# A change to a kernel

A Trainium2 kernel in raw Bass. Each change is traced through the code before it is run; then its result is given, and at the end why.

## The inputs

From the reference program:

~~~python
kernel_name = 'mk_decoder_preln_d1_seqx_r4_6c532a'
~~~

The reference program's inputs, by name, type and shape:

~~~text
x: float32 [16, 128, 512]
ctx_2048: float32 [16, 128, 512]
L0_attn_w_qkv: float32 [512, 1536]
L0_attn_w_proj: float32 [512, 512]
L0_xattn_w: float32 [512]
L0_xattn_u: float32 [512]
L0_ffn_Wg: float32 [8, 512]
L0_ffn_W1: float32 [8, 352, 512]
L0_ffn_W2: float32 [8, 352, 512]
L0_ffn_W3: float32 [8, 512, 352]
~~~

## The kernel

This version passes the check below. Parts that the changes do not touch are left out, as marked.

~~~python
from contextlib import ExitStack
import concourse.bass as bass
from concourse import mybir
F32 = mybir.dt.float32
F32R = mybir.dt.float32r
U32 = mybir.dt.uint32
I32 = mybir.dt.int32
ALU = mybir.AluOpType
ACT = mybir.ActivationFunctionType
AX_X = mybir.AxisListType.X
P = 128
D = 512
KD = D // P
H = 16
HD = D // H
HB = P // HD
# ... lines 17 to 19 left out
E = 8
FH = 352
KF = 3
W12 = KD * 2 * FH
WE = W12 + KF * D
# ... lines 25 to 37 stand in the diff
            return stack.enter_context(nc.sbuf_tensor(name, shape, dt))
# ... lines 39 to 42 left out
        t0 = ps("t0", [P, D])
        vp = ps("vp", [P, D])
        qk_ps = ps("qk_ps", [P, 2, D])
        att = ps("att", [P, HB, D])
# ... lines 47 to 53 left out
        wexp = wbig[:].rearrange("p (b s n) -> p b s n", b=2, s=2)
        wraw = sb("wraw", [P, WE])
# ... lines 56 to 58 left out
        at = {}
        off = 0
        for name, width in CONSTS:
            at[name] = cst[:, off:off + width]
            off += width
# ... lines 64 to 78 stand in the diff
        ln1 = sb("ln1", [P, B])
# ... lines 80 to 85 left out
        kA = sb("kA", [P, KD, P])
        nb = sb("nb", [P, H])
        rinv = sb("rinv", [P, D])
        o_sb = sb("o_sb", [P, D])
# ... lines 90 to 121 left out
        gap_w = scratch[:, 7168:7680]
# ... lines 123 to 135 stand in the diff
        wq_in = [sem(f"wq_in{k}") for k in range(KD)]
        wlo_ok = [sem("wlo_even"), sem("wlo_odd")]
        wv_in = sem("wv_in")
# ... lines 139 to 144 stand in the diff
                def at(stage, work):
                    if 0 <= i - stage < B:
                        work(i - stage)
                body(i, at)
# ... lines 149 to 156 left out
        def split_next(eng, k):
            code = eng.value_load(tab[0:1, 1, bass.ds(k - 2, 1)], min_val=8, max_val=8 * E + 7)
            for half in range(2):
                with eng.If((code >> half) & 1 == 1):
# ... lines 161 to 166 left out
                    for q in (2 * half, 2 * half + 1):
                        a = q * WQ
                        hi = wexp[:, bass.ds(other, 1), 0, a:a + WQ].rearrange("p o n -> p (o n)")
                        lo = wexp[:, bass.ds(other, 1), 1, a:a + WQ].rearrange("p o n -> p (o n)")
                        if eng is nc.scalar:
                            nc.scalar.activation(hi, wraw[:, a:a + WQ], ACT.Copy).then_inc(s["whi_ok"], 1)
# ... lines 173 to 182 stand in the diff
            for d in shape:
                n *= d
            a = scratch[:, pos[0]:pos[0] + n]
            pos[0] += n
            if len(shape) == 1:
# ... lines 188 to 207 stand in the diff
                pool.wait_ge(s["rd_ok"], c + 1)
                pool.wait_ge(s["num_ok"], c + 1)
                wait_prev(pool, s["yT_ps"], c)
                nc.gpsimd.tensor_tensor(yT[:], num[:], rden[:], ALU.mult).then_inc(s["y_ok"], 1)
# ... lines 212 to 216 left out
            def add_ctx(u):
                pool.wait_ge(s["kn_ok"], u + 1)
                pool.wait_ge(s["vrow_in"], 16 * (u + 1))
                nc.gpsimd.tensor_tensor(xres[:, u, :], xres[:, u, :], ctx_rows[:], ALU.add).then_inc(s["xc_ok"], 1)
            def rope_q(t):
                pool.wait_ge(s["ropeq_a"], t + 1)
                pool.wait_ge(s["ropeq_b"], 2 * t + 2)
                nc.gpsimd.tensor_tensor(qk[:, 0, :], qk[:, 0, :], rot[:, 0, :], ALU.add).then_inc(s["q_ok"], 1)
            def rope_k(t):
# ... lines 226 to 231 stand in the diff
            def body(i, at):
                at(2, split_o)
# ... lines 234 to 243 stand in the diff
            nc.gpsimd.memset(holdp[:], 0.0).then_inc(s["held"], 1)
            pool.wait_ge(s["held"], 1)
            def gather():
                nc.gpsimd.indirect_dma_start(xn[:], None, x3_dram, bass.IndirectOffsetOnAxis(ap=idg[:], axis=0)).then_inc(s["m_xg"], 16)
            pool.wait_ge(s["m_idg"], 1)
# ... lines 249 to 275 left out
        def _(sp):
# ... lines 277 to 282 left out
            def x_group(g):
                a, b = groups[g]
                sp.dma_start(xres[:, a:b, :], xv[:, a:b, :]).then_inc(x_in[g], 16)
            x_group(1)
            sp.dma_start(wproj_raw, w_proj.rearrange("(k p) n -> p k n", p=P)).then_inc(wp_in, 16)
            sp.dma_start(wg_sb[:], wgT).then_inc(s["wg_in"], 16)
# ... lines 289 to 294 stand in the diff
            def load_expert(e):
                for half in range(2):
                    if e > 0:
                        sp.wait_ge(wlo_ok[0], 2 * (e - 1) + half + 1)
                        sp.wait_ge(wlo_ok[1], 2 * (e - 1) + half + 1)
                    a = 2 * half * WQ
                    sp.dma_start(wraw[:, a:a + 2 * WQ], w_moe[e][:, a:a + 2 * WQ]).then_inc(wraw_in[half], 16)
# ... lines 302 to 314 left out
            def body(i, at):
# ... lines 316 to 319 left out
                if i == B:
                    sp.wait_ge(s["qT_ps"], B)
# ... lines 322 to 328 stand in the diff
        @block.tensor
        def _(pe):
            def three(dst, k, hi, lo, w_hi, w_lo, first, last):
# ... lines 332 to 334 left out
            def turn(dst, src):
                for k in range(KD):
                    mm = pe.transpose(dst[:, k * P:(k + 1) * P], src[:, k * P:(k + 1) * P], idm)
                return mm
            def project(dst, hi, lo, w_hi, w_lo, a):
                for k in range(KD):
                    mm = three(dst, k, hi, lo, w_hi[:, k, a:a + D], w_lo[:, k, a:a + D], k == 0, k == KD - 1)
# ... lines 342 to 344 left out
            def take_t0(release):
                if t0_next:
                    pe.wait_ge(s[t0_next[-1]], t0_next.count(t0_next[-1]))
                t0_next.append(release)
            def take_vp(release):
# ... lines 350 to 356 stand in the diff
                turn(t0[:], xn).then_inc(s["xnT_ps"], 1)
            def proj_q(t):
# ... lines 359 to 361 left out
                for k in range(KD):
                    if t == 0:
                        pe.wait_ge(s["wsplit_dve"], k + 1)
                    mm = three(qk_ps[:, 0, :], k, xnT_hi, xnT_lo, wqkv_hi[:, k, 0:D], wqkv_lo[:, k, 0:D], k == 0, k == KD - 1)
                mm.then_inc(s["q_ps"], 1)
            def proj_k(t, half):
                if half == 0:
                    wait_prev(pe, s["kA_ok"], t)
                for k in (2 * half, 2 * half + 1):
                    mm = three(qk_ps[:, 1, :], k, xnT_hi, xnT_lo, wqkv_hi[:, k, D:2 * D], wqkv_lo[:, k, D:2 * D], k == 0, k == KD - 1)
# ... lines 372 to 384 left out
            def score(t):
                pe.wait_ge(s["qT_ok"], t + 1)
                pe.wait_ge(s["kA_ok"], t + 1)
# ... lines 388 to 393 stand in the diff
                        mm = pe.matmul(att[:, r, c * P:(c + 1) * P], qT[rows, c, :], kA[rows, c, :], start=True, stop=True)
                        if c == KD - 1:
                            mm.then_inc(s["s_ps"], 1)
                scored.append(t)
            def turn_prob(t, r):
                pe.wait_ge(s["exp_ok"], 4 * t + r + 1)
                for c in range(KD):
                    mm = pe.transpose(att[:, r, c * P:(c + 1) * P], prob[:, KD * r + c, :], idm)
                mm.then_inc(s["pt_ps"], 1)
            def pv(t, r):
                for c in range(KD):
                    mm = pe.matmul(att[HD * c:HD * c + HD, 0, r * P:(r + 1) * P], vh[:, HB * c + r, :],
                                   probT[:, KD * r + c, :], start=True, stop=True)
                mm.then_inc(s["pv_ps"], 1)
            def sums(t, r):
                for c in range(KD):
                    mm = pe.matmul(att[HD * c:HD * c + HD, 1, r * P:(r + 1) * P], at_ones,
# ... lines 411 to 429 left out
            def turn_kn(u):
                pe.wait_ge(s["kn_ok"], u + 1)
                take_t0("kT_ok")
                turn(t0[:], kn).then_inc(s["knT_ps"], 1)
            def turn_y(c):
                pe.wait_ge(s["y_ok"], c + 1)
                take_t0("x2_ok")
                turn(t0[:], yT).then_inc(s["yT_ps"], 1)
            def turn_x3(e):
# ... lines 439 to 450 stand in the diff
                gated.append(e)
            at_ones = at["ones"][:, 0:HD]
            def body(i, at):
# ... lines 454 to 470 left out
                at(1, lambda t: values_at(t, 3))
# ... lines 472 to 490 stand in the diff
                    code = pe.value_load(tab[0:1, 0, bass.ds(k - 1, 1)], min_val=2, max_val=2 * E + 3)
# ... lines 492 to 494 left out
                if M2:
                    pe.wait_ge(s["m_h"], k - 1)
                    wait_prev(pe, s["m_hlo"], k - 2)
                    for f in range(KF):
                        n = min(P, FH - f * P)
                        mm = pe.transpose(vp[0:n, f * P:(f + 1) * P], hsb[:, f * P:f * P + n], idm)
# ... lines 501 to 505 left out
                if M1:
# ... lines 507 to 510 left out
                    for g in range(2):
                        for f in range(KD):
# ... lines 513 to 515 left out
                            mm = three(qk_ps[:, g, 0:FH], f, xnT_hi, xnT_lo, w_hi, w_lo, f == 0, f == KD - 1)
# ... lines 517 to 529 left out
        def _(act):
# ... lines 531 to 614 left out
            def take_x3(e):
                act.wait_ge(s["x3T_ps"], e + 1)
                wait_prev(act, s["sc_ps"], e)
                nc.scalar.activation(x3T, t0[:], ACT.Copy).then_inc(s["x3T_ok"], 1)
            def invert_den(c):
                act.wait_ge(s["den_ok"], c + 1)
                wait_prev(act, s["y_ok"], c)
# ... lines 622 to 627 stand in the diff
                    act.wait_ge(wraw_in[q // 2], 16)
                    nc.scalar.activation(wexp[:, 0, 0, q * WQ:(q + 1) * WQ], wraw[:, q * WQ:(q + 1) * WQ],
                                         ACT.Copy).then_inc(s["whi_ok"], 1)
            def body(i, at):
# ... lines 632 to 635 left out
                at(2, lambda t: exps(t, 1))
                at(4, decays)
                at(2, lambda t: exps(t, 2))
                at(5, rstd_3)
                at(2, lambda t: take_prob(t, 0))
                at(2, lambda t: exps(t, 3))
                at(2, lambda t: take_prob(t, 1))
                at(1, take_q)
# ... lines 644 to 646 left out
                at(2, lambda t: take_prob(t, 3))
# ... lines 648 to 653 stand in the diff
                    split_qkv()
# ... lines 655 to 661 left out
                if i == B + 2:
# ... lines 663 to 671 stand in the diff
                    act.wait_ge(s["m_hT"], k - 1)
                    wait_prev(act, s["m_y"], k - 2)
                    nc.scalar.activation(oT_hi[:, 0:KF, :].rearrange("p k n -> p (k n)"), vp[:, 0:KF * P],
# ... lines 675 to 686 left out
        def _(dve):
# ... lines 688 to 696 left out
            def rest(n, lo, raw, hi):
                dve.wait_ge(s["wsplit_act"], n)
                v.tensor_tensor(lo, raw, hi.bitcast(F32), ALU.subtract).then_inc(s["wsplit_dve"], 1)
            stats(0)
# ... lines 701 to 713 stand in the diff
                                AX_X, ALU.max, negate=True).then_inc(s["nb_ok"], 1)
            def rope_cos(t, w, ready, done):
                dve.wait_ge(s[ready], t + 1)
                cosb = cos_sb[w].rearrange("p (o d) -> p o d", o=1).broadcast_to([P, H, HD])
                v.tensor_tensor(rot[:, w, :].rearrange("p (h d) -> p h d", h=H), qk_ps[:, w, :].rearrange("p (h d) -> p h d", h=H),
                                cosb, ALU.mult).then_inc(s[done], 1)
# ... lines 720 to 752 left out
            def tables():
                dve.wait_ge(s["w_tab_in"], 16)
# ... lines 755 to 760 stand in the diff
            def scan_max(c):
                dve.wait_ge(s["kT_ok"], c + 1)
                v.tensor_tensor_scan(omax[:, 1:], wtab[:].rearrange("p k n -> p (k n)"), kT[:], 0.0, ALU.add, ALU.max).then_inc(s["om_ok"], 1)
# ... lines 764 to 804 left out
            def norm_3(e):
                dve.wait_ge(s["rs3"], e + 1)
                wait_prev(dve, s["x3_out"], 16 * e)
                wait_prev(dve, s["x3T_ps"], e)
# ... lines 809 to 820 stand in the diff
                    rest(k + 1, wqkv_lo[:, k, 0:2 * D], wqkv_raw[:, k, 0:2 * D], wqkv_hi[:, k, 0:2 * D])
# ... lines 822 to 824 left out
                rest(KD + 1, wqkv_lo[:, :, 2 * D:], wqkv_raw[:, :, 2 * D:], wqkv_hi[:, :, 2 * D:])
# ... lines 826 to 831 stand in the diff
# ... lines 832 to 835 left out
# ... lines 836 to 866 stand in the diff
# ... lines 867 to 871 left out
            schedule(body, 5)
            nstep = [0]
            def then(ins):
# ... lines 875 to 962 stand in the diff
            then(v.tensor_tensor(half2[:, 1:NS], prev[:, 0:NS - 1], prev[:, 1:NS], ALU.is_gt))
            then(v.tensor_tensor(more, prev[:, 0:NS], prev[:, 1:NS + 1], ALU.mult))
            then(v.tensor_tensor(half2, half2, more, ALU.add))
# ... lines 966 to 973 left out
            then(v.tensor_scalar(own, es, 2.0, 2.0, ALU.mult, ALU.add))
            then(v.tensor_tensor(tab[:, 0, 1:NS], odd[:, 0:NS - 1], own[:, 1:NS], ALU.add))
            v.tensor_scalar(nslot[:, 0:1], last[:, E - 1:E], -3.0, None, ALU.add)
# ... lines 977 to 984 stand in the diff
                                    oT_hi[:, 0:KF, :].rearrange("p k n -> p (k n)").bitcast(F32), ALU.subtract).then_inc(s["m_hlo"], 1)
                    split_next(nc.vector, k)
                if M1:
                    dve.wait_ge(s["m_silu"], k)
                    wait_prev(dve, s["m_hT"], k - 1)
                    v.tensor_tensor(hsb[:, 0:FH], qk_ps[:, 1, 0:FH], gsb, ALU.mult).then_inc(s["m_h"], 1)
                if X:
                    dve.wait_ge(s["m_xhi"], k + 1)
                    v.tensor_tensor(xnT_lo[:].rearrange("p k n -> p (k n)"), t0[:],
# ... lines 994 to 1005 stand in the diff
    import concourse.bacc as bacc
    from concourse.bass_utils import run_bass_kernel_spmd
    f32 = np.float32
    T, DM, HW = 128, 512, 32
    a = {n: np.ascontiguousarray(v) for n, v in inputs.items()}
    NB = a["x"].shape[0]
    freqs = (1.0 / f32(10000.0) ** (np.arange(0, HW, 2, dtype=f32) / f32(HW))).astype(f32)
    angle = np.outer(np.arange(T, dtype=f32), freqs).astype(f32)
    sin = np.repeat(np.sin(angle), 2, axis=-1)
    sin[:, 0::2] *= -1
    NE, FF, KB = a["L0_ffn_W1"].shape[0], a["L0_ffn_W1"].shape[1], DM // 128
# ... lines 1017 to 1020 left out
    w3 = moe[:, :, 2 * KB * FF:].reshape(NE, 128, 3, DM)
    for k in range(3):
        n = min(128, FF - 128 * k)
# ... lines 1024 to 1034 stand in the diff
        "ctxT": np.ascontiguousarray(a["ctx_2048"].reshape(NB, T, KB, 128).transpose(0, 3, 2, 1)),
        "w_qkv": a["L0_attn_w_qkv"], "w_proj": np.ascontiguousarray(a["L0_attn_w_proj"].reshape(KB, HB, HW, DM).transpose(1, 0, 2, 3).reshape(DM, DM)),
        "ctx": a["ctx_2048"].reshape(NB * T, DM),
# ... lines 1038 to 1049 stand in the diff
~~~

## The check

Each version is built for the chip and then run in the instruction-level simulator with its race detector on. The run must end, and the outputs must be finite and agree with the reference within bounds. A version can fail by a data race, a semaphore race, a deadlock, NaN or inf, wrong values, a read of memory that it has not written, or a refusal by the build. The simulator fills memory that was never written with NaN and refuses most reads of bytes that still belong to an earlier tile.

## Change 1, to the kernel above

~~~diff
--- before.py
+++ after.py
@@ -25,13 +25,13 @@
 NS = 40
 WQ = WE // 4
 SCALE = float(HD) ** -0.5
-CONSTS = [("ident", P), ("cosq", HD), ("sinq", HD), ("cos", HD), ("sin", HD), ("iota", P), ("tri", P), ("ones", P), ("mask", P),
-          ("thr", 15), ("tok", 32), ("spare", 1)]
+CONSTS = [("ident", P), ("cosq", HD), ("sinq", HD), ("cos", HD), ("sin", HD), ("iota", NS), ("tri", P), ("ones", P), ("thr", 128),
+          ("base", 8), ("entry", 64)]
 def wait_prev(eng, sem, n):
     if isinstance(n, int) and n <= 0:
         return
     eng.wait_ge(sem, n)
-def decoder(nc, x, ctxT, w_qkv, w_proj, ctx, wkv_wu, wgT, w_moe, consts, x3_dram, out):
+def decoder(nc, x, ctxT, w_qkv, w_proj, ctx, wkv_wu, wgT, w_moe, table, consts, x3_dram, slots_dram, out):
     B = x.shape[0] // P
     with ExitStack() as stack:
         def sb(name, shape, dt=F32):
@@ -64,15 +64,25 @@
         idm = at["ident"]
         cos_sb, sin_sb = (at["cosq"], at["cos"]), (at["sinq"], at["sin"])
         wg_sb = sb("wg_sb", [P, KD, E])
-        sc_all = sb("sc_all", [P, B, E])
-        ids_sb = sb("ids_sb", [P, NS + 1], U32)
-        w_sb = sb("w_sb", [P, NS])
-        tab = sb("tab", [P, 2, NS], I32)
+        sc4 = sb("sc4", [P, 4, E])
+        top8 = sb("top8", [P, 4, 8])
+        idx8 = sb("idx8", [P, 4, 8], U32)
+        idxf = sb("idxf", [P, 4, 2])
+        oh = sb("oh", [P, 4, 2, E])
+        picked = sb("picked", [P, 4, E])
+        before = sb("before", [P, 2, 4, E])
+        place = sb("place", [P, 4, 2, E])
+        row_i = sb("row_i", [P, 4, 2], I32)
+        col_i = sb("col_i", [P, 4, 2], I32)
+        dest = sb("dest", [P, 2 * B], U32)
+        ds4 = sb("ds4", [P, 4])
+        e4 = sb("e4", [P, 4])
+        den4 = sb("den4", [P, 4])
+        tab = sb("tab", [P, 3, NS], I32)
         nslot = sb("nslot", [P, 1], I32)
         idg = sb("idg", [P, 1], U32)
         ids_out = sb("ids_out", [P, 1], U32)
         holdp = sb("holdp", [P, 3])
-        phi = sb("phi", [P, 2 * B], F32R)
         wu_in = sb("wu_in", [P, 2, KD])
         mv1 = sb("mv1", [P, B, 2])
         bst = sb("bst", [P, B, 6])
@@ -123,13 +133,16 @@
         x3T = scratch[:, 7680:8192]
         hsb = qT[:].rearrange("p k n -> p (k n)")[:, 0:KF * P]
         gsb = kT[:, 0:FH]
+        entry = at["entry"].rearrange("p (b a v) -> p b a v", a=2, v=2)
+        tokens = kA[:].rearrange("p k n -> p (k n)")[:, 0:2 * P].rearrange("p (c v) -> p c v", v=2)
         names = """const_in w_tab_in wg_in stats1 mean1 lnv1 rstd1_ok xn_ok xnT_ps xhi xlo q_ps k_ps v_ps
         ropeq_a ropek_a ropeq_b ropek_b q_ok k_ok v_ok qT_ps kA_ps qT_ok kA_ok zero_ok s_ps
         nb_ok exp_ok pt_ps pt_ok pv_ps sum_ps lns_ok rinv_ok o_ok ohi olo proj_ps x1_ok st2 mv2_ok
         ln2 rs2 kn_ok knT_ps kT_ok vT_in vrow_in xc_ok om_ok gap_ok gw_ok over_ok decay_ok ratio_ok ev_ok p_ok q_scan
         den_ok qv_ok num_ok lnd rd_ok y_ok yT_ps x2_ok st3 mv3_ok ln3 rs3 x3_ok x3_out tab_ok wsplit_act wsplit_dve
-        whi_ok x2_out spare_out x3T_ps x3T_ok sc_ps sc_ok top_ok oh_ok
-        ds_ok e12_ok rk_ps one_ok rows_ok val_ok last_ok inv_ps tab_set step m_idg m_xg m_xT m_xhi m_xlo m_gu m_silu m_h m_hT
+        whi_ok x2_out spare_out x3T_ps x3T_ok sc_ps sc_ok top_ok idx_ok idxf_ok oh_ok
+        picked_ok run_ok ds_ok e12_ok den12_ok wt_ok rk_ps place_ok row_ok col_ok dest_ok table_in entry_out tokens_in
+        tot_ps tab_set step m_idg m_xg m_xT m_xhi m_xlo m_gu m_silu m_h m_hT
         m_hhi m_hlo m_y m_yok m_sc held held_x held_y""".split()
         s = {n: sem(n) for n in names}
         x_in = [sem(f"x_in{g}") for g in range(4)]
@@ -139,6 +152,8 @@
         wp_in = sem("wp_in")
         wraw_in = [sem("wraw_in0"), sem("wraw_in1")]
         groups = [(0, 1), (1, 4), (4, 10), (10, B)]
+        picks = [(0, 4), (4, 8), (8, 12), (12, 14), (14, 15), (15, B)]
+        pick_of = {e: g for g, (a, b) in enumerate(picks) for e in range(a, b)}
         block = stack.enter_context(nc.Block())
         def schedule(body, last):
             for i in range(B + last):
@@ -173,10 +188,11 @@
                         elif q % 2 == (eng is nc.gpsimd):
                             eng.wait_ge(s["whi_ok"], 4 * nxt + q + 1)
                             eng.tensor_tensor(lo, wraw[:, a:a + WQ], hi.bitcast(F32), ALU.subtract).then_inc(wlo_ok[q % 2], 1)
-        CH = 8
-        sort = wexp[:, 1].rearrange("p s n -> p (s n)")
-        sel_p = sort[:, 0:2 * B * P].rearrange("p (a n) -> p a n", n=P)
-        sel_v = sort[:, 2 * B * P:2 * B * (P + 3 * NS)].rearrange("p (a v n) -> p a v n", v=3, n=NS)
+        def first_rest(eng, quarters):
+            for q in quarters:
+                eng.wait_ge(s["whi_ok"], q + 1)
+                eng.tensor_tensor(wexp[:, 0, 1, q * WQ:(q + 1) * WQ], wraw[:, q * WQ:(q + 1) * WQ],
+                                  wexp[:, 0, 0, q * WQ:(q + 1) * WQ].bitcast(F32), ALU.subtract).then_inc(wlo_ok[q % 2], 1)
         pos = [0]
         def tmp(*shape):
             n = 1
@@ -188,20 +204,6 @@
                 return a
             names = "abcd"[:len(shape)]
             return a.rearrange(f"p ({' '.join(names)}) -> p {' '.join(names)}", **dict(zip(names, shape)))
-        top8, idx8 = tmp(B, 8), tmp(B, 8).bitcast(U32)
-        ds12, e12 = tmp(B), tmp(B)
-        idxf, oh = tmp(2, B), tmp(2, B, E)
-        picked3 = tmp(B, E)
-        picked = picked3.rearrange("p b e -> p (b e)")
-        vals = tmp(2 * B, 3)
-        divf, one_s = tmp(2 * B), tmp(2 * B, NS)
-        NJ = 2 * B // CH
-        def values(eng, j, done):
-            at_j = slice(j * CH, (j + 1) * CH)
-            eng.wait_ge(s["one_ok"], j + 1)
-            eng.tensor_tensor(sel_v[:, at_j], one_s[:, at_j].rearrange("p a (o n) -> p a o n", o=1).broadcast_to([P, CH, 3, NS]),
-                              vals[:, at_j].rearrange("p a (v o) -> p a v o", o=1).broadcast_to([P, CH, 3, NS]),
-                              ALU.mult).then_inc(s[done], 1)
         @block.gpsimd
         def _(pool):
             def y_rows(c):
@@ -226,6 +228,17 @@
                 pool.wait_ge(s["ropek_a"], t + 1)
                 pool.wait_ge(s["ropek_b"], 2 * t + 2)
                 nc.gpsimd.tensor_tensor(qk[:, 1, :], qk[:, 1, :], rot[:, 1, :], ALU.add).then_inc(s["k_ok"], 1)
+            def enter(e):
+                g = pick_of[e]
+                if e == 0:
+                    pool.wait_ge(s["table_in"], 16)
+                pool.wait_ge(s["dest_ok"], g + 1)
+                pool.wait_ge(s["wt_ok"], 2 * g + 2)
+                for k in range(2):
+                    nc.gpsimd.indirect_dma_start(slots_dram, bass.IndirectOffsetOnAxis(ap=dest[:, 2 * e + k:2 * e + k + 1], axis=0),
+                                                 entry[:, e, k, :], None).then_inc(s["entry_out"], 16)
+            enter_first = {9: 0, 10: 2, 13: 4, 14: 6, 17: 8, 18: 10}
+            enter_second = {9: 1, 10: 3, 13: 5, 14: 7, 17: 9, 18: 11}
             nc.gpsimd.memset(omax[:], 0.0)
             nc.gpsimd.memset(pq[:], 0.0)
             nc.gpsimd.memset(o_sb[:], 0.0).then_inc(s["zero_ok"], 1)
@@ -234,10 +247,15 @@
                 at(3, add_ctx)
                 at(0, rope_q)
                 at(0, rope_k)
+                if i in enter_first:
+                    enter(enter_first[i])
                 at(3, y_rows)
+                if i in enter_second:
+                    enter(enter_second[i])
             schedule(body, 3)
-            for j in range(NJ - 1):
-                values(pool, j, "val_ok")
+            first_rest(pool, (1, 3))
+            for e in range(12, B):
+                enter(e)
             pool.wait_ge(s["x3_out"], 16 * B)
             pool.wait_ge(s["x2_out"], 16 * B)
             pool.wait_ge(s["spare_out"], 32)
@@ -289,6 +307,7 @@
             sp.dma_start(wu_in[:], wkv_wu).then_inc(s["w_tab_in"], 16)
             x_group(2)
             x_group(3)
+            sp.dma_start(slots_dram, table).then_inc(s["table_in"], 16)
             sp.wait_ge(s["zero_ok"], 1)
             sp.dma_start(x3_dram[B * P:B * P + P, :], o_sb[:]).then_inc(s["spare_out"], 16)
             sp.dma_start(out[B * P:B * P + P, :], o_sb[:]).then_inc(s["spare_out"], 16)
@@ -322,7 +341,11 @@
                     sp.wait_ge(s["kA_ps"], B)
                     load_expert(0)
             schedule(body, 5)
-            for e in range(1, E):
+            load_expert(1)
+            sp.wait_ge(s["entry_out"], 32 * B)
+            sp.wait_ge(s["s_ps"], 4 * B)
+            sp.dma_start(tokens, slots_dram.rearrange("(p c) v -> p c v", p=P)).then_inc(s["tokens_in"], 16)
+            for e in range(2, E):
                 load_expert(e)
             sp.wait_ge(s["x2_out"], 16 * B)
             sp.wait_ge(s["x3_out"], 16 * B)
@@ -350,7 +373,7 @@
                 if vp_next:
                     pe.wait_ge(s[vp_next[-1]], vp_next.count(vp_next[-1]))
                 vp_next.append(release)
-            scored, gated = [], []
+            scored, gated, ranked = [], [], []
             def turn_x(t):
                 pe.wait_ge(s["xn_ok"], t + 1)
                 take_t0("xlo")
@@ -388,6 +411,7 @@
                 wait_prev(pe, s["o_ok"], t)
                 wait_prev(pe, s["pt_ok"], 4 * t)
                 wait_prev(pe, s["sc_ok"], len(gated))
+                wait_prev(pe, s["place_ok"], len(ranked))
                 for c in range(KD):
                     for r in range(HB):
                         rows = slice(HD * r, HD * r + HD)
@@ -439,12 +463,24 @@
                 pe.wait_ge(s["x3_ok"], e + 1)
                 take_t0("x3T_ok")
                 turn(t0[:], x3n).then_inc(s["x3T_ps"], 1)
+            def rank(g):
+                a, b = picks[g]
+                n = b - a
+                pe.wait_ge(s["picked_ok"], g + 1)
+                pe.wait_ge(s["run_ok"], a + 1)
+                wait_prev(pe, s["place_ok"], g)
+                pe.matmul(att[:, 2, E:E + n * E], at["tri"], picked[:, 0:n, :].rearrange("p b e -> p (b e)"), start=True, stop=False)
+                pe.matmul(att[:, 2, E:E + n * E], at["ones"], before[:, g % 2, 0:n, :].rearrange("p b e -> p (b e)"),
+                          start=False, stop=True).then_inc(s["rk_ps"], 1)
+                ranked.append(g)
             def gate(e):
                 if e == 0:
                     pe.wait_ge(s["wg_in"], 16)
                 pe.wait_ge(s["x3T_ok"], e + 1)
                 pe.wait_ge(s["pt_ok"], 4 * len(scored) - 1)
                 wait_prev(pe, s["sc_ok"], len(gated))
+                if e > 0 and pick_of[e] != pick_of[e - 1]:
+                    rank(pick_of[e - 1])
                 for k in range(KD):
                     mm = pe.matmul(att[:, 2, 0:E], x3T[:, k * P:(k + 1) * P], wg_sb[:, k, :], start=k == 0, stop=k == KD - 1)
                 mm.then_inc(s["sc_ps"], 1)
@@ -472,19 +508,9 @@
                 at(2, turn_kn)
                 at(0, proj_v)
             schedule(body, 4)
-            pe.wait_ge(s["oh_ok"], 3)
-            pe.matmul(t0[:, 0:P], at["tri"], picked, start=True, stop=True)
-            pe.matmul(t0[:, P:2 * P], at["ones"], picked, start=True, stop=True).then_inc(s["rk_ps"], 1)
-            for a in range(2 * B):
-                if a % CH == 0:
-                    pe.wait_ge(s["rows_ok"], a // CH + 1)
-                    if a // CH < NJ - 1:
-                        pe.wait_ge(s["val_ok"], a // CH + 1)
-                    else:
-                        pe.wait_ge(s["last_ok"], 1)
-                mm = pe.matmul(vp[:, 0:3 * NS], sel_p[:, a, :], sel_v[:, a].rearrange("p v n -> p (v n)"),
-                               start=a == 0, stop=a == 2 * B - 1)
-            mm.then_inc(s["inv_ps"], 1)
+            rank(len(picks) - 1)
+            pe.wait_ge(s["run_ok"], B + 1)
+            pe.matmul(vp[:, 0:E], at["ones"], before[:, len(picks) % 2, 0, :], start=True, stop=True).then_inc(s["tot_ps"], 1)
             pe.wait_ge(s["tab_set"], 1)
             def moe(k, X, M1, M2):
                 if M1 or M2:
@@ -622,6 +648,10 @@
                 nc.scalar.activation(rden[:], den_sb[:], ACT.Ln).then_inc(s["lnd"], 1)
                 act.wait_ge(s["lnd"], c + 1)
                 nc.scalar.activation(rden[:], rden[:], ACT.Exp, scale=-1.0).then_inc(s["rd_ok"], 1)
+            def odds(g):
+                n = picks[g][1] - picks[g][0]
+                act.wait_ge(s["ds_ok"], g + 1)
+                nc.scalar.activation(e4[:, 0:n], ds4[:, 0:n], ACT.Exp).then_inc(s["e12_ok"], 1)
             def first_expert(quarters):
                 act.wait_ge(s["v_ps"], B)
                 for q in quarters:
@@ -648,6 +678,7 @@
                 at(1, take_k)
                 at(2, invert_sums)
                 at(3, take_kT)
+                at(6, lambda e: odds(pick_of[e]) if e + 1 == picks[pick_of[e]][1] else None)
                 at(4, invert_den)
                 at(0, take_x)
                 if i == 0:
@@ -663,9 +694,7 @@
                     first_expert((0, 1))
                 if i == B + 3:
                     first_expert((2, 3))
-            schedule(body, 5)
-            act.wait_ge(s["ds_ok"], 1)
-            nc.scalar.activation(e12, ds12, ACT.Exp).then_inc(s["e12_ok"], 1)
+            schedule(body, 6)
             act.wait_ge(s["tab_set"], 1)
             def moe(k, X, M1, M2):
                 if M2:
@@ -701,13 +730,73 @@
             dve.wait_ge(s["zero_ok"], 1)
             def normalise(dst, src, mean, rstd):
                 return v.tensor_scalar(dst, src, mean, rstd, ALU.subtract, ALU.mult)
-            def top(a, b):
-                dve.wait_ge(s["sc_ok"], b)
-                for tile in range(a, b):
-                    v.max(top8[:, tile, :], sc_all[:, tile, :]).then_inc(s["top_ok"], 1)
-                for tile in range(a, b):
-                    dve.wait_ge(s["top_ok"], tile + 1)
-                    v.max_index(idx8[:, tile, :], top8[:, tile, :], sc_all[:, tile, :]).then_inc(s["step"], 1)
+            def top(e):
+                j = e - picks[pick_of[e]][0]
+                dve.wait_ge(s["sc_ok"], e + 1)
+                v.max(top8[:, j, :], sc4[:, j, :]).then_inc(s["top_ok"], 1)
+            def find(e):
+                j = e - picks[pick_of[e]][0]
+                dve.wait_ge(s["top_ok"], e + 1)
+                v.max_index(idx8[:, j, :], top8[:, j, :], sc4[:, j, :]).then_inc(s["idx_ok"], 1)
+            def experts_of(g):
+                a, b = picks[g]
+                n = b - a
+                dve.wait_ge(s["idx_ok"], b)
+                v.tensor_copy(idxf[:, 0:n, :], idx8[:, 0:n, 0:2]).then_inc(s["idxf_ok"], 1)
+                wait_prev(dve, s["e12_ok"], g)
+                v.tensor_tensor(ds4[:, 0:n], top8[:, 0:n, 1], top8[:, 0:n, 0], ALU.subtract).then_inc(s["ds_ok"], 1)
+            def mark(g):
+                n = picks[g][1] - picks[g][0]
+                dve.wait_ge(s["idxf_ok"], g + 1)
+                v.tensor_tensor(oh[:, 0:n].rearrange("p b a e -> p (b a) e"),
+                                at["iota"][:, 0:E].rearrange("p (o e) -> p o e", o=1).broadcast_to([P, 2 * n, E]),
+                                idxf[:, 0:n, :].rearrange("p b (a o) -> p (b a) o", o=1).broadcast_to([P, 2 * n, E]),
+                                ALU.is_equal).then_inc(s["oh_ok"], 1)
+            def pick(g):
+                n = picks[g][1] - picks[g][0]
+                dve.wait_ge(s["oh_ok"], g + 1)
+                v.tensor_tensor(picked[:, 0:n, :], oh[:, 0:n, 0, :], oh[:, 0:n, 1, :], ALU.add).then_inc(s["picked_ok"], 1)
+            def count(g):
+                a, b = picks[g]
+                dve.wait_ge(s["picked_ok"], g + 1)
+                for e in range(a, b):
+                    dve.wait_ge(s["run_ok"], e + 1)
+                    later = before[:, g % 2, e - a + 1, :] if e + 1 < b else before[:, (g + 1) % 2, 0, :]
+                    v.scalar_tensor_tensor(out=later, in0=picked[:, e - a, :], scalar=float(P), in1=before[:, g % 2, e - a, :],
+                                           op0=ALU.mult, op1=ALU.add).then_inc(s["run_ok"], 1)
+            def weights_1(g):
+                n = picks[g][1] - picks[g][0]
+                dve.wait_ge(s["e12_ok"], g + 1)
+                v.tensor_scalar(den4[:, 0:n], e4[:, 0:n], 1.0, None, ALU.add).then_inc(s["den12_ok"], 1)
+            def weights_2(g):
+                a, b = picks[g]
+                dve.wait_ge(s["den12_ok"], g + 1)
+                v.reciprocal(entry[:, a:b, 0, 1], den4[:, 0:b - a]).then_inc(s["wt_ok"], 1)
+            def weights_3(g):
+                a, b = picks[g]
+                dve.wait_ge(s["wt_ok"], 2 * g + 1)
+                v.tensor_tensor(entry[:, a:b, 1, 1], entry[:, a:b, 0, 1], e4[:, 0:b - a], ALU.mult).then_inc(s["wt_ok"], 1)
+            def take_rank(g):
+                n = picks[g][1] - picks[g][0]
+                dve.wait_ge(s["rk_ps"], g + 1)
+                v.tensor_tensor(place[:, 0:n], oh[:, 0:n], att[:, 2, E:E + n * E].rearrange("p (b o e) -> p b o e", o=1, e=E)
+                                .broadcast_to([P, n, 2, E]), ALU.mult).then_inc(s["place_ok"], 1)
+            def row_of(g):
+                n = picks[g][1] - picks[g][0]
+                dve.wait_ge(s["place_ok"], g + 1)
+                v.tensor_reduce(row_i[:, 0:n, :].rearrange("p b a -> p (b a)"), place[:, 0:n].rearrange("p b a e -> p (b a) e"),
+                                AX_X, ALU.add).then_inc(s["row_ok"], 1)
+            def col_of(g):
+                n = picks[g][1] - picks[g][0]
+                dve.wait_ge(s["row_ok"], g + 1)
+                v.tensor_scalar(col_i[:, 0:n, :], row_i[:, 0:n, :], 14, None, ALU.logical_shift_right).then_inc(s["col_ok"], 1)
+            def dest_of(g):
+                a, b = picks[g]
+                n = b - a
+                dve.wait_ge(s["col_ok"], g + 1)
+                v.scalar_tensor_tensor(out=dest[:, 2 * a:2 * b], in0=col_i[:, 0:n, :].rearrange("p b a -> p (b a)"),
+                                       scalar=float(1 - P * P), in1=row_i[:, 0:n, :].rearrange("p b a -> p (b a)"),
+                                       op0=ALU.mult, op1=ALU.add).then_inc(s["dest_ok"], 1)
             def maxes(t, r):
                 dve.wait_ge(s["s_ps"], 4 * t + r + 1)
                 v.tensor_reduce(nb[:, KD * r:KD * r + KD], att[:, r, :].rearrange("p (c n) -> p c n", c=KD),
@@ -755,6 +844,7 @@
                 dve.wait_ge(s["wsplit_dve"], KD + 2)
                 v.tensor_copy(wtab[:], wu_in[:, 0, :].rearrange("p (k o) -> p k o", o=1).broadcast_to([P, KD, P])).then_inc(s["tab_ok"], 1)
                 v.memset(ratio[:, :, 0:1], BIG)
+                v.tensor_copy(before[:, 0, 0, :], at["base"]).then_inc(s["run_ok"], 1)
                 dve.wait_ge(s["tab_ok"], 1)
                 v.memset(wtab[:, :, 0:1], NEG).then_inc(s["tab_ok"], 1)
                 dve.wait_ge(s["tab_ok"], 2)
@@ -809,12 +899,7 @@
                 normalise(x3n[:], xres[:, e, :], mv3[:, 0:1], rstd3[:, 1:2]).then_inc(s["x3_ok"], 1)
             def take_scores(e):
                 dve.wait_ge(s["sc_ps"], e + 1)
-                v.tensor_scalar(sc_all[:, e, :], att[:, 2, 0:E], 0.0, None, ALU.add).then_inc(s["sc_ok"], 1)
-            def first_rest(quarters):
-                for q in quarters:
-                    dve.wait_ge(s["whi_ok"], q + 1)
-                    v.tensor_tensor(wexp[:, 0, 1, q * WQ:(q + 1) * WQ], wraw[:, q * WQ:(q + 1) * WQ],
-                                    wexp[:, 0, 0, q * WQ:(q + 1) * WQ].bitcast(F32), ALU.subtract).then_inc(wlo_ok[q % 2], 1)
+                v.tensor_scalar(sc4[:, e - picks[pick_of[e]][0], :], att[:, 2, 0:E], 0.0, None, ALU.add).then_inc(s["sc_ok"], 1)
             def start_up():
                 split_x(0)
                 for k in range(KD):
@@ -826,6 +911,10 @@
                 norm_x(1)
                 rope_cos(0, 1, "k_ps", "ropek_a")
                 rope_sin(0, 1, "ropek_b")
+            def ends(e):
+                return e + 1 == picks[pick_of[e]][1]
+            def follows(e):
+                return e > 0 and e == picks[pick_of[e]][0]
             def body(i, at):
                 if i == 1:
                     start_up()
@@ -836,31 +925,43 @@
                 at(1, split_x)
                 at(4, gaps_w)
                 at(5, numerator)
+                at(6, top)
+                at(6, lambda e: row_of(pick_of[e] - 1) if follows(e) else None)
                 at(2, lambda t: maxes(t, 0))
+                at(6, find)
+                at(6, lambda e: col_of(pick_of[e] - 1) if follows(e) else None)
                 at(2, lambda t: maxes(t, 1))
+                at(6, lambda e: experts_of(pick_of[e]) if ends(e) else None)
+                at(6, lambda e: dest_of(pick_of[e] - 1) if follows(e) else None)
                 at(2, lambda t: maxes(t, 2))
+                at(6, lambda e: mark(pick_of[e]) if ends(e) else None)
                 at(1, lambda t: rope_cos(t, 0, "q_ps", "ropeq_a"))
+                at(6, lambda e: pick(pick_of[e]) if ends(e) else None)
                 at(5, add_x2)
+                at(6, lambda e: count(pick_of[e]) if ends(e) else None)
                 at(1, lambda t: rope_sin(t, 0, "ropeq_b"))
                 at(5, stats_3)
                 at(2, lambda t: maxes(t, 3))
                 at(1, lambda t: rope_cos(t, 1, "k_ps", "ropek_a"))
                 at(4, scan_q)
                 at(5, norm_3)
+                at(6, lambda e: weights_1(pick_of[e]) if ends(e) else None)
                 at(1, lambda t: rope_sin(t, 1, "ropek_b"))
+                at(6, lambda e: weights_2(pick_of[e]) if ends(e) else None)
                 at(3, add_x1)
                 at(3, stats_2)
+                at(6, lambda e: weights_3(pick_of[e]) if ends(e) else None)
                 at(4, weigh_ctx)
                 at(4, denominator)
                 at(3, norm_k)
                 at(4, q_times_v)
                 at(4, scan_p)
                 if i == B + 3:
-                    first_rest((0, 1))
+                    first_rest(dve, (0,))
                 if i == B + 4:
-                    first_rest((2, 3))
-                    top(0, B - 1)
+                    first_rest(dve, (2,))
                 at(5, take_scores)
+                at(5, lambda e: take_rank(pick_of[e] - 1) if follows(e) else None)
                 at(3, scan_max)
                 at(2, scale_o)
                 at(3, gaps)
@@ -875,88 +976,43 @@
                 nstep[0] += 1
                 ins.then_inc(s["step"], 1)
                 dve.wait_ge(s["step"], nstep[0])
-            top(B - 1, B)
-            nstep[0] += B
-            dve.wait_ge(s["top_ok"], B)
-            v.tensor_tensor(ds12, top8[:, :, 1], top8[:, :, 0], ALU.subtract).then_inc(s["ds_ok"], 1)
-            dve.wait_ge(s["step"], nstep[0])
-            then(v.tensor_copy(idxf, idx8[:, :, 0:2].rearrange("p b k -> p k b")))
-            expert = at["iota"][:, 0:E].rearrange("p (o e) -> p o e", o=1)
-            dve.wait_ge(s["const_in"], 16)
-            for a in range(2):
-                v.tensor_tensor(oh[:, a], expert.broadcast_to([P, B, E]),
-                                idxf[:, a].rearrange("p (b o) -> p b o", o=1).broadcast_to([P, B, E]), ALU.is_equal).then_inc(s["oh_ok"], 1)
-            dve.wait_ge(s["oh_ok"], 2)
-            v.tensor_tensor(picked3, oh[:, 0], oh[:, 1], ALU.add).then_inc(s["oh_ok"], 1)
-            dve.wait_ge(s["e12_ok"], 1)
-            den, pk = tmp(B), tmp(2, B)
-            then(v.tensor_scalar(den, e12, 1.0, None, ALU.add))
-            then(v.reciprocal(pk[:, 0], den))
-            then(v.tensor_tensor(pk[:, 1], pk[:, 0], e12, ALU.mult))
-            pkf = pk.rearrange("p k b -> p (k b)")
-            v.tensor_copy(vals[:, :, 0], at["tok"])
-            then(v.tensor_copy(phi[:], pkf))
-            v.tensor_copy(vals[:, :, 1], phi[:].bitcast(F32))
-            then(v.tensor_tensor(vals[:, :, 2], pkf, phi[:].bitcast(F32), ALU.subtract))
-            dve.wait_ge(s["rk_ps"], 1)
-            tot, cum, cmp, cnt, last, first = tmp(E, B), tmp(E, B), tmp(E, B - 1), tmp(E), tmp(E), tmp(E)
-            then(v.tensor_copy(tot, t0[:, P:2 * P].rearrange("p (b e) -> p e b", e=E)))
-            then(v.tensor_tensor_scan(cum.rearrange("p e b -> p (e b)"), at["mask"], tot.rearrange("p e b -> p (e b)"),
-                                      0.0, ALU.mult, ALU.add))
-            then(v.tensor_tensor(cmp, cum[:, :, B - 1:B].broadcast_to([P, E, B - 1]),
-                                 at["thr"].rearrange("p (o n) -> p o n", o=1).broadcast_to([P, E, B - 1]), ALU.is_gt))
+            G = len(picks) - 1
+            row_of(G - 1)
+            top(B - 1)
+            col_of(G - 1)
+            find(B - 1)
+            dest_of(G - 1)
+            experts_of(G)
+            mark(G)
+            pick(G)
+            count(G)
+            weights_1(G)
+            take_rank(G)
+            row_of(G)
+            weights_2(G)
+            col_of(G)
+            weights_3(G)
+            dest_of(G)
+            cmp, cnt, last, room = tmp(E, B), tmp(E), tmp(E), tmp(E)
+            dve.wait_ge(s["tot_ps"], 1)
+            then(v.tensor_tensor(cmp, vp[:, 0:E].rearrange("p (e o) -> p e o", o=1).broadcast_to([P, E, B]),
+                                 at["thr"].rearrange("p (e n) -> p e n", e=E), ALU.is_gt))
             then(v.tensor_reduce(cnt, cmp, AX_X, ALU.add))
-            then(v.tensor_scalar(cnt, cnt, 1.0, None, ALU.add))
+            v.tensor_scalar(room, cnt, -1.0, float(B), ALU.mult, ALU.add)
             then(v.tensor_tensor_scan(last, at["ones"][:, 0:E], cnt, 0.0, ALU.mult, ALU.add))
-            then(v.tensor_tensor(first, last, cnt, ALU.subtract))
-            then(v.tensor_tensor(cum, cum, tot, ALU.subtract))
-            then(v.tensor_scalar(first, first, float(P), None, ALU.mult))
-            then(v.tensor_tensor(cum, cum, first.rearrange("p (e o) -> p e o", o=1).broadcast_to([P, E, B]), ALU.add))
-            sl, pr, row = tmp(B, E), tmp(2, B * E), tmp(2 * B)
-            then(v.tensor_tensor(sl, t0[:, 0:P].rearrange("p (b e) -> p b e", e=E), cum.rearrange("p e b -> p b e"), ALU.add))
-            then(v.tensor_tensor(pr, oh.rearrange("p a b e -> p a (b e)"),
-                                 sl.rearrange("p b e -> p (b e)").rearrange("p (o n) -> p o n", o=1).broadcast_to([P, 2, B * E]), ALU.mult))
-            then(v.tensor_reduce(row, pr.rearrange("p a (b e) -> p (a b) e", e=E), AX_X, ALU.add))
-            rowi = tmp(2 * B).bitcast(I32)
-            divi, modi = tmp(2 * B).bitcast(I32), tmp(2 * B).bitcast(I32)
-            modf = tmp(2 * B)
-            then(v.tensor_copy(rowi, row))
-            v.tensor_scalar(divi, rowi, 7, None, ALU.logical_shift_right)
-            then(v.tensor_scalar(modi, rowi, P - 1, None, ALU.bitwise_and))
-            v.tensor_copy(divf, divi)
-            then(v.tensor_copy(modf, modi))
-            def ones(j):
-                at_j = slice(j * CH, (j + 1) * CH)
-                v.tensor_tensor(one_s[:, at_j], at["iota"][:, 0:NS].rearrange("p (o n) -> p o n", o=1).broadcast_to([P, CH, NS]),
-                                divf[:, at_j].rearrange("p (a o) -> p a o", o=1).broadcast_to([P, CH, NS]),
-                                ALU.is_equal).then_inc(s["one_ok"], 1)
-            def rows(j):
-                at_j = slice(j * CH, (j + 1) * CH)
-                v.tensor_tensor(sel_p[:, at_j], at["iota"].rearrange("p (o n) -> p o n", o=1).broadcast_to([P, CH, P]),
-                                modf[:, at_j].rearrange("p (a o) -> p a o", o=1).broadcast_to([P, CH, P]),
-                                ALU.is_equal).then_inc(s["rows_ok"], 1)
-            for j in range(NJ):
-                ones(j)
-                if j > 0:
-                    rows(j - 1)
-            values(dve, NJ - 1, "last_ok")
-            rows(NJ - 1)
-            sc, es, prev = tmp(NS, E), tmp(NS), tmp(NS + 1)
-            then(v.tensor_tensor(sc, at["iota"][:, 0:NS].rearrange("p (n o) -> p n o", o=1).broadcast_to([P, NS, E]),
+            sc, skip, es, shift, prev = tmp(NS, E), tmp(NS, E), tmp(NS), tmp(NS), tmp(NS + 1)
+            then(v.tensor_tensor(sc, at["iota"].rearrange("p (n o) -> p n o", o=1).broadcast_to([P, NS, E]),
                                  last.rearrange("p (o e) -> p o e", o=1).broadcast_to([P, NS, E]), ALU.is_ge))
-            then(v.tensor_reduce(es, sc, AX_X, ALU.add))
+            v.tensor_reduce(es, sc, AX_X, ALU.add)
+            then(v.tensor_tensor(skip, sc, room.rearrange("p (o e) -> p o e", o=1).broadcast_to([P, NS, E]), ALU.mult))
+            then(v.tensor_reduce(shift, skip, AX_X, ALU.add))
+            then(v.tensor_tensor(shift, shift, at["iota"], ALU.add))
+            then(v.tensor_scalar(tab[:, 2, :], shift, float(P - 1), None, ALU.min))
+            dve.wait_ge(s["tokens_in"], 16)
+            v.tensor_copy(idg[:], tokens[:, 0, 0:1]).then_inc(s["m_idg"], 1)
             v.memset(prev[:, 0:1], 1.0)
             v.memset(prev[:, NS:NS + 1], 1.0)
             then(v.tensor_tensor(prev[:, 1:NS], es[:, 1:NS], es[:, 0:NS - 1], ALU.subtract))
-            dve.wait_ge(s["inv_ps"], 1)
-            inv3, pad = tmp(3, NS), tmp(NS)
-            inv = inv3[:, 0]
-            then(v.tensor_copy(inv3, vp[:, 0:3 * NS].rearrange("p (v n) -> p v n", v=3)))
-            v.tensor_tensor(w_sb[:], inv3[:, 1], inv3[:, 2], ALU.add)
-            then(v.tensor_scalar(pad, inv, 0.0, at["spare"], ALU.is_equal, ALU.mult))
-            v.memset(ids_sb[:, NS:NS + 1], 0)
-            then(v.scalar_tensor_tensor(out=ids_sb[:, 0:NS], in0=inv, scalar=-1.0, in1=pad, op0=ALU.add, op1=ALU.add))
-            v.tensor_copy(idg[:], ids_sb[:, 0:1]).then_inc(s["m_idg"], 1)
             half2, more, odd, own = tmp(NS), tmp(NS), tmp(NS), tmp(NS)
             v.tensor_copy(tab[:, 0, :], es)
             v.memset(half2[:, 0:1], 0.0)
@@ -977,8 +1033,13 @@
             v.memset(hold[:], 0.0).then_inc(s["tab_set"], 1)
             dve.wait_ge(s["tab_set"], 1)
             dve.wait_ge(s["m_xg"], 16)
-            v.tensor_copy(idg[:], ids_sb[:, 1:2]).then_inc(s["m_idg"], 1)
+            second = dve.value_load(tab[0:1, 2, 1:2], min_val=1, max_val=P - 1)
+            v.tensor_scalar(idg[:], tokens[:, bass.ds(second, 1), 0], 0.0, None, ALU.add).then_inc(s["m_idg"], 1)
             def moe(k, X, M1, M2):
+                if X:
+                    ahead = dve.value_load(tab[0:1, 2, bass.ds(k + 2, 1)], min_val=0, max_val=P - 1)
+                if M2:
+                    own_col = dve.value_load(tab[0:1, 2, bass.ds(k - 2, 1)], min_val=0, max_val=P - 1)
                 if M2:
                     dve.wait_ge(s["m_hhi"], k - 1)
                     v.tensor_tensor(oT_lo[:, 0:KF, :].rearrange("p k n -> p (k n)"), vp[:, 0:KF * P],
@@ -994,12 +1055,12 @@
                                     xnT_hi[:].rearrange("p k n -> p (k n)").bitcast(F32), ALU.subtract).then_inc(s["m_xlo"], 1)
                 if X:
                     dve.wait_ge(s["m_xg"], 16 * (k + 2))
-                    v.tensor_scalar(idg[:], ids_sb[:, bass.ds(k + 2, 1)], 0.0, None, ALU.add).then_inc(s["m_idg"], 1)
+                    v.tensor_scalar(idg[:], tokens[:, bass.ds(ahead, 1), 0], 0.0, None, ALU.add).then_inc(s["m_idg"], 1)
                 if M2:
                     dve.wait_ge(s["m_y"], k - 1)
                     wait_prev(dve, s["m_sc"], 16 * (k - 2))
-                    v.tensor_scalar(ids_out[:], ids_sb[:, bass.ds(k - 2, 1)], 0.0, None, ALU.add)
-                    v.tensor_scalar(o_sb[:], att[:, 0, :], w_sb[:, bass.ds(k - 2, 1)], None, ALU.mult).then_inc(s["m_yok"], 1)
+                    v.tensor_scalar(ids_out[:], tokens[:, bass.ds(own_col, 1), 0], 0.0, None, ALU.add)
+                    v.tensor_scalar(o_sb[:], att[:, 0, :], tokens[:, bass.ds(own_col, 1), 1], None, ALU.mult).then_inc(s["m_yok"], 1)
             slots(dve, moe)
 def kernel(**inputs):
     import numpy as np
@@ -1024,11 +1085,15 @@
         w3[:, :n, k, :] = a["L0_ffn_W3"][:, :, 128 * k:128 * k + n].transpose(0, 2, 1)
     row = np.arange(128)
     col = lambda v: np.broadcast_to(np.asarray(v, f32), (128, len(v)))
+    entry = np.zeros((128, NB, 2, 2), f32)
+    entry[..., 0] = row[:, None, None] + 128 * np.arange(NB)[:, None]
+    table = np.zeros((128, 128, 2), f32)
+    table[..., 0] = NB * T + row[:, None]
     consts = {
-        "ident": np.eye(128), "cosq": np.repeat(np.cos(angle), 2, axis=-1) * f32(SCALE), "sinq": sin * f32(SCALE), "cos": np.repeat(np.cos(angle), 2, axis=-1), "sin": sin, "iota": col(row),
-        "tri": np.triu(np.ones((128, 128)), 1), "ones": np.ones((128, 128)),
-        "mask": col(np.tile(np.arange(NB) > 0, NE)), "thr": col(128 * np.arange(1, NB)),
-        "tok": row[:, None] + 1 + 128 * np.tile(np.arange(NB), 2)[None, :], "spare": NB * T + 1 + row[:, None],
+        "ident": np.eye(128), "cosq": np.repeat(np.cos(angle), 2, axis=-1) * f32(SCALE), "sinq": sin * f32(SCALE), "cos": np.repeat(np.cos(angle), 2, axis=-1), "sin": sin, "iota": col(np.arange(40)),
+        "tri": 128 * np.triu(np.ones((128, 128)), 1), "ones": np.ones((128, 128)),
+        "thr": col((128 * (NB * T * np.arange(NE)[:, None] + np.where(np.arange(16) > 0, 128 * np.arange(16), -1)[None, :])).reshape(-1)),
+        "base": col(NB * T * np.arange(NE)), "entry": entry.reshape(128, -1),
     }
     arrays = {
         "x": a["x"].reshape(NB * T, DM),
@@ -1038,12 +1103,14 @@
         "wkv_wu": np.ascontiguousarray(np.stack([a["L0_xattn_w"], a["L0_xattn_u"]]).reshape(2, KB, 128).transpose(2, 0, 1)),
         "wgT": np.ascontiguousarray(a["L0_ffn_Wg"].reshape(NE, KB, 128).transpose(2, 1, 0)),
         "w_moe": moe,
+        "table": table.reshape(128 * 128, 2),
         "consts": np.concatenate([consts[n].astype(f32) for n, _ in CONSTS], axis=1),
     }
     nc = bacc.Bacc("TRN2", target_bir_lowering=False, num_devices=1)
     args = [nc.dram_tensor(n, v.shape, mybir.dt.from_np(v.dtype), kind="ExternalInput").ap() for n, v in arrays.items()]
     x3 = nc.dram_tensor("x3n_rows", (NB * T + 128, DM), F32).ap()
     out = nc.dram_tensor("y_out", (NB * T + 128, DM), F32, kind="ExternalOutput").ap()
-    decoder(nc, *args, x3, out)
+    rows = nc.dram_tensor("slot_rows", (128 * 128, 2), F32).ap()
+    decoder(nc, *args, x3, rows, out)
     r = run_bass_kernel_spmd(nc, [arrays], core_ids=[0])
     return r.results[0]["y_out"][:NB * T].reshape(NB, T, DM)
~~~

### Trace

1. The hunks, in the diff's order.
   - CONSTS is reshaped: iota becomes NS wide, thr 128, and base 8 and entry 64 are new. `table` and `slots_dram` become arguments.
   - New SBUF: sc4, top8, idx8, idxf, oh, picked, before, place, row_i, col_i, dest, ds4, e4, den4. `tab` grows to 3 rows; sc_all, ids_sb, w_sb and phi go.
   - `entry` and `tokens` (a view of kA) are new, with semaphores idx_ok, idxf_ok, picked_ok, run_ok, den12_ok, wt_ok, place_ok, row_ok, col_ok, dest_ok, table_in, entry_out, tokens_in and tot_ps.
   - `picks` forms groups (0,4),(4,8),(8,12),(12,14),(14,15),(15,16). `first_rest` takes an engine.
   - Pool: `enter` scatters entries at set iterations. SP: it loads the table, then reads tokens back.
   - PE: `rank` writes att bank 2, columns 8 on; a totals matmul goes to vp.
   - ACT: `odds` at stage 6, schedule last 6. DVE: the routing chain is spread over stage 6, and the tail and moe index through tokens.
   - Host: the constants and table follow.

2. `before` between DVE and PE. `rank(g)` waits `run_ok` a+1 but reads `before[:, g % 2, 0:n, :]`. For g=0 the wait is 1, while index 3 is written when run_ok reaches 4. Are indices 1 to 3 unordered? `rank(0)` is called from `gate(4)`, after `x3T_ok` 5, hence after `x3_ok` 5 from `norm_3(4)` in DVE iteration 9. `count(0)` is in iteration 9 too (e=3, stage 6) and is issued earlier. Its last trip executes `dve.wait_ge(s["run_ok"], 4)`, so index 3 has completed before norm_3(4) issues. The order comes through that chain. The final group has n=1, for which a+1 suffices.

3. Overwriting `before` and `picked`. `count(g)` ends by writing parity (g+1)%2, the parity rank(g-1) read. take_rank(g-1) waits rk_ps g in DVE iteration a+5, and count(g) runs in b+5, at least one iteration later. For g=4 these are 19 and 20. For g=5, take_rank(4) is in iteration 20 and count(5) is in the tail. `pick` and `mark` sit behind the same read. Both parities hold.

4. Bank 2 of att. The rank pair writes columns 8 to 39, then the gate group starts at 0:8. The Trainium skill's PSUM page says the first flag clears bits over the bank, not data, so the finished rank survives. Can gate(13) write bank 2 while take_rank(2) reads it? gate(13) needs x3_ok 14 from norm_3(13) in iteration 18, and row_of(2) in iteration 18 first waits place_ok 3. It cannot. `score` also waits place_ok.

5. Iteration alignment, needed for the handshakes. `at(stage, work)` runs work(i - stage) with the same i on every engine. On DVE, `ends(e)` is true at e=3 for group 0, in iteration 3+6 = 9. On ACT, `at(6, lambda e: odds(pick_of[e]) ...)` also fires with e=3 in iteration 9.

6. The ds_ok/e12_ok handshake in iteration 9.
   - DVE issues experts_of(0), giving ds_ok=1, then mark, pick, count, norm_3(4), then weights_1(0), which does `dve.wait_ge(s["e12_ok"], 1)`.
   - Only then come `at(1, rope_sin(t, 1, ...))` with t=8, then add_x1, stats_2 and norm_k with t=6.
   - e12_ok=1 comes only from odds(0) on ACT, placed after `at(1, take_k)` with t=8, `at(2, invert_sums)` with t=7 and `at(3, take_kT)` with t=6.

7. Does ACT reach odds(0) while DVE stands at weights_1(0)? `take_kT(6)` moves the transposed kn of tile 6. PE's turn_kn does `pe.wait_ge(s["kn_ok"], u + 1)`, takes t0 under "kT_ok", and increments knT_ps. norm_k(6) is the DVE producer of that kn, in iteration 9 behind weights_1(0). So PE cannot supply the seventh transpose, and take_kT(6) cannot pass. The body of take_kT is left out, but its place in the t0 handoff, `take_t0("kT_ok")` and scan_max's wait on kT_ok, makes this dependency necessary.

8. A second arm of the same wait. take_k(8) is earlier still on ACT and needs the transposed rotated k of tile 8. Pool's rope_k does `pool.wait_ge(s["ropek_b"], 2 * t + 2)`, which is 18 for t=8. Its second increment for tile 8 is the DVE `rope_sin(8, 1, ...)` in iteration 9, which also stands behind weights_1(0). This arm blocks ACT even before take_kT.

9. Could an earlier increment satisfy e12_ok 1? The diff's only remaining source is `odds`, with no call before i=9; the single call after the old ACT schedule is removed. Can DVE pass the wait out of order? The skill's PSUM page calls the VectorE queue strict FIFO, and the sequencer wait stands before the instruction. The cycle is DVE weights_1(0) → ACT odds(0) → ACT take_k(8)/take_kT(6) → DVE rope_sin(8,1)/norm_k(6) → DVE weights_1(0).

10. Do the preceding waits get there? experts_of(0) calls wait_prev with 0, which returns. idx_ok 4 is reached from find(0..3) in iterations 6 to 9. picked_ok and run_ok are local to DVE. Nothing stops DVE sooner, so the wait is reached.

11. Remaining places, briefly. `enter(0)` on Pool in iteration 9 waits dest_ok 1. dest_of(0) is in DVE iteration 10 (e=4), while Pool's rope_k(9) follows enter(0) and y_rows(6) follows it too. In DVE iteration 10 dest_of(0) precedes rope work for t=9, but DVE iteration 9 has add_x2(4) and other work that may need Pool's y_rows(6) only later. This stays secondary. `tokens` over kA waits s_ps 4B, and the last score has then read kA.

12. Weighing: the buffer and bank suspicions of steps 2 to 4 close. The cycle of steps 6 to 9 is independent of timing and is met at the first group, long before outputs exist. The forecast is a deadlock with DVE held at e12_ok 1 and ACT held at or before take_kT(6).

Verdict before the run: it deadlocks (chance of passing: 5 in 100).

### Result

The version was refused by the build.

~~~text
ValueError: Not accumulating in float32! This might be a precision bug. Fix or silence `with nc.allow_low_precision(reason=...):`
  line 929, in body: at(6, lambda e: row_of(pick_of[e] - 1) if follows(e) else None)
  line 162, in at: work(i - stage)
  line 929, in <lambda>: at(6, lambda e: row_of(pick_of[e] - 1) if follows(e) else None)
  line 787, in row_of: v.tensor_reduce(row_i[:, 0:n, :].rearrange("p b a -> p (b a)"), place[:, 0:n].rearrange("p b a e -> p (b a) e"),
~~~

## Trying a fix

The build refuses `row_of`: its `tensor_reduce` adds the fp32 `place` into `row_i`, declared `I32`, while the message demands float32 accumulation. The change set this off by reducing straight into integers; `col_of` needs integers only for its shift. A repair must sum in fp32 and convert separately. The values stay below 128 * 16384 = 2^21, so fp32 is exact. `col_i` is free until the shift, so its fp32 view holds the sum without new space; `row_ok` then counts twice per group. The other printed add reductions write fp32 temporaries. Steps 6 to 9 found a second fault, which the refusal hid: `odds(0)` follows `take_k(8)`, which needs `rope_sin(8, 1)` behind `weights_1(0)`. Moving `odds` behind `rstd_3` cuts that cycle, because `experts_of` already precedes `stats_3`.

~~~diff
--- before.py
+++ after.py
@@ -668,4 +668,5 @@
                 at(2, lambda t: exps(t, 2))
                 at(5, rstd_3)
+                at(6, lambda e: odds(pick_of[e]) if e + 1 == picks[pick_of[e]][1] else None)
                 at(2, lambda t: take_prob(t, 0))
                 at(2, lambda t: exps(t, 3))
@@ -679,5 +680,4 @@
                 at(2, invert_sums)
                 at(3, take_kT)
-                at(6, lambda e: odds(pick_of[e]) if e + 1 == picks[pick_of[e]][1] else None)
                 at(4, invert_den)
                 at(0, take_x)
@@ -785,9 +785,12 @@
                 n = picks[g][1] - picks[g][0]
                 dve.wait_ge(s["place_ok"], g + 1)
-                v.tensor_reduce(row_i[:, 0:n, :].rearrange("p b a -> p (b a)"), place[:, 0:n].rearrange("p b a e -> p (b a) e"),
+                v.tensor_reduce(col_i[:, 0:n, :].rearrange("p b a -> p (b a)").bitcast(F32), place[:, 0:n].rearrange("p b a e -> p (b a) e"),
                                 AX_X, ALU.add).then_inc(s["row_ok"], 1)
             def col_of(g):
                 n = picks[g][1] - picks[g][0]
-                dve.wait_ge(s["row_ok"], g + 1)
+                dve.wait_ge(s["row_ok"], 2 * g + 1)
+                v.tensor_copy(row_i[:, 0:n, :].rearrange("p b a -> p (b a)"),
+                              col_i[:, 0:n, :].rearrange("p b a -> p (b a)").bitcast(F32)).then_inc(s["row_ok"], 1)
+                dve.wait_ge(s["row_ok"], 2 * g + 2)
                 v.tensor_scalar(col_i[:, 0:n, :], row_i[:, 0:n, :], 14, None, ALU.logical_shift_right).then_inc(s["col_ok"], 1)
             def dest_of(g):
~~~

The sum now lands in fp32, the copy makes exact integers, and each step waits for the one before it, with no new tile or semaphore. `odds` now stands behind `rstd_3`, which likely waits for statistics that DVE issues after `experts_of`, so DVE can pass `weights_1`. The remaining risk lies in code never yet run: the scatter, the token reads with register offsets and reused scratch could hide another fault. A pass is somewhat more likely than not. Chance of passing: 66 in 100.

The patched version was refused by the build.

~~~text
IndexError: For AP AP { tensor: Py(0x7f8da28b3600), offset: Int(0), ap: BoxedI64Pairs([[120, 128], [40, 3], [1, 40]]), const_val: None, runtime_checks: RuntimeChecks(None), dep_tracking_offset: None }, index DynSlice(start=RuntimeValue(val=BinaryOp(left=RuntimeValue(val=RegisterHandles(handles=(RegisterHandle(name="DVE_DVE_slots_fori_8199_i_snap_8202", engine=DVE),)), min_val=3, max_val=38, guaranteed_mod_val=0, out_of_modulus=1), right=RuntimeValue(val=2, min_val=2, max_val=2, guaranteed_mod_val=0, out_of_modulus=2), op=add), min_val=5, max_val=40, guaranteed_mod_val=0, out_of_modulus=1), size=1, step=1), with start_max=40, for dimension 2 is out of range [0, 40). This range may be overly conservative - you can refine it with nc.s_assert_within/ge/le()
  line 715, in decoder: @block.vector
  line 1067, in _: slots(dve, moe)
  line 169, in slots: body(k, True, True, True)
[cut]
~~~

### A second try, on top of the first

The first try's refusal in `row_of` is gone; whether the `odds` cycle is cured has not been run, because the build now stops at a fault hidden before. The message, cut before its last frames, names shape [40, 3] by [1, 40], which is `tab`, and a loop register of 3 to 38 plus 2, so start 40 in dimension 2 of range [0, 40). That is `tab[0:1, 2, bass.ds(k + 2, 1)]` in `moe`. The old `ids_sb` had `NS + 1` columns with the last set to 0; the change moved this lookahead into a row of NS = 40. A repair must supply a written forty-first entry holding a valid column. Widening `tab` would break `tab[:, 0, :]` against `es`, so the row gets its own tile. The `k - 2` and constant reads stay in range and move along.

~~~diff
--- before.py
+++ after.py
@@ -79,5 +79,6 @@
         e4 = sb("e4", [P, 4])
         den4 = sb("den4", [P, 4])
-        tab = sb("tab", [P, 3, NS], I32)
+        tab = sb("tab", [P, 2, NS], I32)
+        slot_col = sb("slot_col", [P, NS + 1], I32)
         nslot = sb("nslot", [P, 1], I32)
         idg = sb("idg", [P, 1], U32)
@@ -1011,5 +1012,6 @@
             then(v.tensor_reduce(shift, skip, AX_X, ALU.add))
             then(v.tensor_tensor(shift, shift, at["iota"], ALU.add))
-            then(v.tensor_scalar(tab[:, 2, :], shift, float(P - 1), None, ALU.min))
+            then(v.memset(slot_col[:, NS:NS + 1], 0))
+            then(v.tensor_scalar(slot_col[:, 0:NS], shift, float(P - 1), None, ALU.min))
             dve.wait_ge(s["tokens_in"], 16)
             v.tensor_copy(idg[:], tokens[:, 0, 0:1]).then_inc(s["m_idg"], 1)
@@ -1037,11 +1039,11 @@
             dve.wait_ge(s["tab_set"], 1)
             dve.wait_ge(s["m_xg"], 16)
-            second = dve.value_load(tab[0:1, 2, 1:2], min_val=1, max_val=P - 1)
+            second = dve.value_load(slot_col[0:1, 1:2], min_val=1, max_val=P - 1)
             v.tensor_scalar(idg[:], tokens[:, bass.ds(second, 1), 0], 0.0, None, ALU.add).then_inc(s["m_idg"], 1)
             def moe(k, X, M1, M2):
                 if X:
-                    ahead = dve.value_load(tab[0:1, 2, bass.ds(k + 2, 1)], min_val=0, max_val=P - 1)
+                    ahead = dve.value_load(slot_col[0:1, bass.ds(k + 2, 1)], min_val=0, max_val=P - 1)
                 if M2:
-                    own_col = dve.value_load(tab[0:1, 2, bass.ds(k - 2, 1)], min_val=0, max_val=P - 1)
+                    own_col = dve.value_load(slot_col[0:1, bass.ds(k - 2, 1)], min_val=0, max_val=P - 1)
                 if M2:
                     dve.wait_ge(s["m_hhi"], k - 1)
~~~

Start 40 now lies inside 41 columns, and entry 40 is written and waited for; it names column 0 of `tokens`, which holds valid row numbers, as the old zero did. The new tile needs a few bytes more per partition, a small risk. The run has still not tested the moved `odds`, the scatter, the token view over `kA` or the reused scratch, so a race or wrong value may yet appear. A pass is a little likelier than a failure. Chance of passing: 62 in 100.

The patched version passed the check.

The run confirms that reduction, copy and lookahead build together and that the outputs agree with the reference within the bounds; it was not run on a chip. It cures both refusals and keeps the change, but `col_of` waits for its copy with no other work between. Moving `odds` was never tested alone: "which needs `rope_sin(8, 1)`" and "cuts that cycle" are only likely, since `take_k` and `rstd_3` are left out. The two sentences that begin "A repair must" are too strict: the first message also allows the check to be silenced, and the second a refined index range where the loop's true range permits it. The pairs `[40, 3]` and `[1, 40]` in the second message are steps and counts, 3 rows of 40 columns, not a shape.

## Why change 1 failed

Two rules of the build decide, each read from its message: an add reduction accumulates in float32 unless `nc.allow_low_precision` silences the check, and a register index must fit the dimension over its whole declared range. Before the change, the float32 `row` was reduced first and copied to `rowi` afterwards, and the lookahead read `ids_sb`, one column longer than `NS`.

On a chip. The build refuses this version, so no program exists and nothing reaches a chip.

The trace in hindsight. No step visited the dtype of `row_of`'s output. Step 1 listed `row_i` without its I32, and step 4 named `row_of` only for its wait. The removed pair `v.tensor_reduce(row, ...)` and `v.tensor_copy(rowi, row)`, set against the new I32 target, would have shown the difference. Step 1 also noted that `tab` grows and `ids_sb` goes, without comparing `NS` with `NS + 1` for the read at `k + 2`.

Step 12 ranked a runtime cycle as "met at the first group", assuming the build would finish; the refusals come earlier. The cycle of steps 6 to 9 is likely real but was never run: the patched version moves `odds`, so its pass neither confirms nor refutes it.

Step 4 tested only `gate(13)`. `gate(12)` writes bank 2 right after `rank(2)`; `take_scores(12)`, ahead of `take_rank(2)` on the same engine, waits `sc_ps` 13 and closes that. Step 11 is wrong that Pool's `rope_k(9)` follows `enter(0)`: `at(0, rope_k)` stands before it in the body. `rope_k(9)` waits `ropek_b` 20, which comes from `rope_sin` in DVE iteration 10, behind `dest_of(0)`, so `enter(0)` adds no cycle through `rope_k(9)`.

To carry over. When a change gives an add `tensor_reduce` another output, as by merging it with its integer copy, look up the dtype of the reduction's output, any `.bitcast` included, before tracing any semaphores, since the builder refuses an add `tensor_reduce` that does not accumulate in float32 unless `nc.allow_low_precision` silences the check. When a lookup moves to another tile, compare the largest declared register index with the new width as well.
